# A change to a kernel

A Trainium2 kernel in Tile for eight cores. Each change is traced through the code before it is run; then its result is given, and at the end why.

## The inputs

From the reference program:

~~~python
kernel_name = 'mk_adaln_d1_jaxref_r8_ed65a6'
_drawn_inputs = setup_float32
def setup_float32(seed: int=0):
    np.random.seed(seed)
    _w = jnp.asarray
    def _L0_attn_setup():
        import jax, jax.numpy as jnp
        import numpy as np
        H = 512
        D = H // 4
        key = jax.random.key(0)
        k1, k2, k3, k4, k5 = jax.random.split(key, 5)
        x = jax.random.normal(k1, (4, 512, H), dtype=jnp.float32)
        s_in = 1.0 / np.sqrt(H)
        Wqkv = jax.random.normal(k2, (H, 3 * D), dtype=jnp.float32) * s_in
        bqkv = jax.random.normal(k3, (3 * D,), dtype=jnp.float32) * 0.01
        Wo = jax.random.normal(k4, (D, H), dtype=jnp.float32) * (1.0 / np.sqrt(D))
        bo = jax.random.normal(k5, (H,), dtype=jnp.float32) * 0.01
        return {'x': x, 'Wqkv': Wqkv, 'bqkv': bqkv, 'Wo': Wo, 'bo': bo}
    _L0_attn_in = _L0_attn_setup()
    def _L0_ffn_setup():
        import jax, jax.numpy as jnp
        import numpy as np
        NUM_EXPERTS = 4
        HIDDEN = 512
        RANK = 8
        ALPHA = 8.0
        SCALE = ALPHA / RANK
        key = jax.random.key(0)
        ks = jax.random.split(key, 6)
        B, T, H, E, R = (4, 512, HIDDEN, NUM_EXPERTS, RANK)
        x = jax.random.normal(ks[0], (B, T, H), dtype=jnp.float32)
        W_up = jax.random.normal(ks[1], (H, H), dtype=jnp.float32) / np.sqrt(H)
        gate_w = jax.random.normal(ks[2], (E, H), dtype=jnp.float32) / np.sqrt(H)
        expert_bias = jnp.zeros((E,), dtype=jnp.float32)
        lora_A = jax.random.normal(ks[3], (E, R, H), dtype=jnp.float32) / np.sqrt(H)
        lora_B = jax.random.normal(ks[4], (E, H, R), dtype=jnp.float32) * 0.01
        return {'x': x, 'W_up': W_up, 'gate_w': gate_w, 'expert_bias': expert_bias, 'lora_A': lora_A, 'lora_B': lora_B}
    _L0_ffn_in = _L0_ffn_setup()
    _L0_c = _w((lambda *s: np.random.randn(*s).astype(np.float32) * 0.05)(4, 512))
    _L0_wmod = _w((lambda *s: np.random.randn(*s).astype(np.float32) * 0.05)(512, 6 * 512) * 512 ** (-0.5))
    _d = {'L0_attn_x': _L0_attn_in['x'], 'L0_attn_Wqkv': _L0_attn_in['Wqkv'], 'L0_attn_bqkv': _L0_attn_in['bqkv'], 'L0_attn_Wo': _L0_attn_in['Wo'], 'L0_attn_bo': _L0_attn_in['bo'], 'L0_ffn_W_up': _L0_ffn_in['W_up'], 'L0_ffn_gate_w': _L0_ffn_in['gate_w'], 'L0_ffn_expert_bias': _L0_ffn_in['expert_bias'], 'L0_ffn_lora_A': _L0_ffn_in['lora_A'], 'L0_ffn_lora_B': _L0_ffn_in['lora_B'], 'L0_c': _L0_c, 'L0_wmod': _L0_wmod}
    _x0 = _d['L0_attn_x']
    _d['L0_attn_x'] = jax.random.normal(jax.random.fold_in(jax.random.key(0), 1), (4, 512, 512), dtype=_x0.dtype)
    del _x0
    return _d
def setup_float32(seed=0):
    import zlib
    import numpy as np
    out = dict(_drawn_inputs(seed))
    spreads = {'L0_ffn_expert_bias': (0.0, 0.8)}
    factors = {'L0_attn_Wqkv': 2.671,
     'L0_attn_bqkv': 8.0,
     'L0_attn_Wo': 2.689,
     'L0_attn_bo': 8.0,
     'L0_ffn_gate_w': 8.0,
     'L0_ffn_lora_A': 8.0,
     'L0_ffn_lora_B': 8.0}
    for name, (base, spread) in spreads.items():
        noise = np.random.default_rng([zlib.crc32(name.encode()), seed]).standard_normal(out[name].shape)
        drawn = base * np.exp(spread * noise) if base else spread * noise
        out[name] = jnp.asarray(drawn.astype(out[name].dtype))
    for name, factor in factors.items():
        out[name] = (out[name] * factor).astype(out[name].dtype)
    return out
def setup_inputs():
    return {k: jnp.asarray(v).astype(jnp.bfloat16) for k, v in setup_float32(0).items()}
~~~

## The kernel

This version passes the check below.

~~~python
import concourse.bass as bass
import concourse.tile as tile
from concourse import mybir
from concourse.masks import make_identity
from concourse.libnrt import (
    PhysicalAddress,
    get_dma_mask_from_physical,
    logical_to_physical_core_id,
)
BF = mybir.dt.bfloat16
HF = mybir.dt.float16
F32 = mybir.dt.float32
U32 = mybir.dt.uint32
AF = mybir.ActivationFunctionType
OP = mybir.AluOpType
AX = mybir.AxisListType
ET = mybir.EngineType
P = 128
H = 512
EPS = 1e-5
ZS = 1.0 / 32.0
def input_shard_spec():
    b = ("core_a", "core_b")
    return {
        "L0_attn_x": (b, None, None),
        "L0_wmod": (None, ("core_a", "core_b", "hbm")),
    }
GROUPS = [[(1, 2, 3), (4, 5, 6, 7)], [(1,), (2,), (3,), (4, 5, 6, 7)]]
def kernel(tc, ins, outs):
    nc = tc.nc
    ins = {k: v[:] for k, v in ins.items()}
    out = outs[0][:].flatten_outer_dims()
    with (
        tc.sbuf_pool(name="const", bufs=1) as cp,
        tc.sbuf_pool(name="work", bufs=2) as wp,
        tc.psum_pool(name="pwarm", bufs=1) as pw,
        tc.psum_pool(name="pmm", bufs=7) as pp,
    ):
        stage = [
            [cp.tile([P, H], BF, name=f"st{t}_{r}") for r in range(1, 8)]
            for t in range(2)
        ]
        every = cp.tile([1, 8, 384], HF, name="every")
        shared = [every[:]] + [s[:] for row in stage for s in row]
        with tc.collective(
            replica_groups=[list(range(8))], shared_outs=shared, sems=7
        ) as cc:
            with tc.manual_schedule():
                body(tc, nc, ins, out, cp, wp, pw, pp, every, stage, cc)
def body(tc, nc, ins, out, cp, wp, pw, pp, every, stage, cc):
    V, S, G, T, D = nc.vector, nc.scalar, nc.gpsimd, nc.tensor, nc.sync
    def ps(name, shape=(P, H), dt=F32):
        return pp.tile(list(shape), dt, name="mm")
    c_sb = cp.tile([P, 4, 4], BF, name="c_sb")
    D.dma_start(out=c_sb[:], in_=ins["L0_c"].rearrange("b (p k) -> p b k", k=4))
    x_sb = cp.tile([P, 4, H], BF, name="x_sb")
    x = ins["L0_attn_x"][0]
    wm = cp.tile([P, 4, 384], BF, name="wm")
    for t in range(4):
        if t == 2:
            D.dma_start(
                out=wm[:], in_=ins["L0_wmod"].rearrange("(p k) n -> p k n", k=4)
            )
        D.dma_start(out=x_sb[:, t, :], in_=x[t * P : (t + 1) * P, :])
    wqkv = cp.tile([P, 4, 384], BF, name="wqkv")
    D.dma_start(
        out=wqkv[:], in_=ins["L0_attn_Wqkv"].rearrange("(p k) n -> p k n", k=4)
    )
    bq3 = cp.tile([3, P], BF, name="bq3")
    D.dma_start(out=bq3[:], in_=ins["L0_attn_bqkv"].rearrange("(k p) -> k p", p=P))
    wo = cp.tile([P, H], BF, name="wo")
    D.dma_start(out=wo[:], in_=ins["L0_attn_Wo"])
    bo = cp.tile([P, 4], BF, name="bo")
    D.dma_start(out=bo[:], in_=ins["L0_attn_bo"].rearrange("(p q) -> p q", q=4))
    ga36 = cp.tile([36, H], BF, name="ga36")
    D.dma_start(out=ga36[0:32, :], in_=ins["L0_ffn_lora_A"].flatten_outer_dims())
    D.dma_start(out=ga36[32:36, :], in_=ins["L0_ffn_gate_w"])
    wup = cp.tile([P, 4, H], BF, name="wup")
    D.dma_start(out=wup[:], in_=ins["L0_ffn_W_up"].rearrange("(p q) h -> p q h", q=4))
    lb = cp.tile([P, 4, 4, 8], BF, name="lb")
    D.dma_start(
        out=lb[:], in_=ins["L0_ffn_lora_B"].rearrange("e (p q) r -> p e q r", q=4)
    )
    row40 = cp.tile([1, 40], BF, name="row40")
    V.memset(row40[:], 0.0)
    V.memset(row40[:, 36:40], -3.0e38)
    D.dma_start(
        out=row40[:, 32:36], in_=ins["L0_ffn_expert_bias"].rearrange("(o c) -> o c", o=1)
    )
    S.preload_act_table_set("natural_log_exp_and_others")
    warm = cp.tile([P, H], HF, name="warm")
    V.memset(warm[:], 0.0)
    ident = cp.tile([P, P], HF, name="ident")
    make_identity(nc, ident[:])
    ones = cp.tile([P, P], HF, name="ones")
    V.memset(ones[:], 1.0)
    epst = cp.tile([P, 1], F32, name="epst")
    V.memset(epst[:], EPS)
    eidx = cp.tile([P, 4, 8], F32, name="eidx")
    for e in range(4):
        V.memset(eidx[:, e, :], float(e))
    one1 = ones[0:1, 0:1]
    orow = ones[0:1, :]
    wps = pw.tile([P, H], F32, name="wps")
    def dummy(n, cols=H):
        for _ in range(n):
            T.matmul(
                wps[:, 0:cols], warm[:, 0:P], warm[:, 0:cols], start=True, stop=True
            )
    dummy(4)
    half = T.partition_id() % 2
    dummy(4)
    xh = cp.tile([P, 4, H], HF, name="xh")
    xT = cp.tile([P, 4, H], HF, name="xT")
    mv = cp.tile([P, 4, 2], F32, name="mv")
    rs = cp.tile([P, 4], F32, name="rs")
    nm = cp.tile([P, 1], F32, name="nm")
    sts = [cp.tile([P, 6], F32, name=f"st{t}") for t in range(4)]
    def stats(t):
        V.bn_stats(sts[t][:], x_sb[:, t, :])
    def aggr(t):
        V.bn_aggr(mv[:, t, :], sts[t][:])
    def rstd(t):
        l = wp.tile([P, 2], F32, name="l1")
        S.activation(l[:], mv[:, t : t + 2, 1], AF.Ln, bias=epst[:])
        S.activation(rs[:, t : t + 2], l[:], AF.Exp, scale=-0.5)
    def norm(t):
        V.tensor_scalar(
            xh[:, t, :], x_sb[:, t, :], mv[:, t, 0:1], rs[:, t : t + 1],
            op0=OP.subtract, op1=OP.mult,
        )
    def ln_tr(t):
        tp = ps("tp", (P, 4, P), HF)
        for q in range(4):
            T.transpose(
                tp[:, q, :],
                xh[:, t, :].rearrange("p (n q) -> p q n", q=4)[:, q, :],
                ident[:],
            )
        return tp
    def ln_out(eng, t, tp):
        o = xT[:, :, t * P : (t + 1) * P]
        if eng is S:
            S.copy(o, tp[:])
        else:
            V.tensor_copy(o, tp[:])
    sg = cp.tile([P, 4, 4], F32, name="sg")
    S.activation(sg[:], c_sb[:], AF.Exp, scale=-1.0)
    V.tensor_scalar_add(sg[:], sg[:], 1.0)
    stats(0)
    V.reciprocal(sg[:], sg[:])
    sc = cp.tile([P, 4, 2, 4], HF, name="sc")
    for d in range(2):
        G.tensor_mul(sc[:, :, d, :], c_sb[:], sg[:])
    stats(1)
    mps = ps("mps", (8, 384))
    sc8 = sc[:].rearrange("p b d k -> p (b d) k")
    for k in range(4):
        T.matmul(mps[:], sc8[:, :, k], wm[:, k, :], start=(k == 0), stop=(k == 3))
    aggr(0)
    aggr(1)
    rstd(0)
    V.scalar_tensor_tensor(
        nm[:], mv[:, 1, 0:1], -1.0, rs[:, 1:2], op0=OP.mult, op1=OP.mult
    )
    norm(0)
    S.activation(xh[:, 1, :], x_sb[:, 1, :], AF.Identity, scale=rs[:, 1:2], bias=nm[:])
    stats(2)
    stats(3)
    mine = cp.tile([8, 384], HF, name="mine")
    S.copy(mine[:], mps[:])
    n = cc.remote_dma_broadcast_einops(
        every[:], mine[:], remote_sem=cc.sems[0], rearrange="R (S p) f -> S p R f"
    )
    tp0 = ln_tr(0)
    dummy(2)
    tp1 = ln_tr(1)
    ln_out(S, 0, tp0)
    aggr(2)
    aggr(3)
    rstd(2)
    ln_out(S, 1, tp1)
    dummy(2)
    aT = cp.tile([P, 4, 36], HF, name="aT")
    aps = ps("a", (P, 4, 36))
    for k in range(4):
        T.matmul(
            aps[:, k, :], ga36[:].rearrange("p (n k) -> p k n", k=4)[:, k, :],
            ident[0:36, 0:36], start=True, stop=True,
        )
    dummy(3)
    norm(2)
    norm(3)
    tp2 = ln_tr(2)
    tp3 = ln_tr(3)
    ln_out(S, 2, tp2)
    ln_out(V, 3, tp3)
    S.copy(aT[:], aps[:])
    cc.wait_inc(cc.sems[0], n, acquire=[every[:]])
    ev = every[:].rearrange("b r f -> b (r f)")
    mp = ps("mp", (P, 6, 4))
    def mod_cols(j):
        w = ev[:, j * H : (j + 1) * H].rearrange("b (n q) -> b q n", q=4)
        for q in range(4):
            T.matmul(mp[:, j, q : q + 1], w[:, q, :], one1, start=True, stop=True)
    mod_cols(1)
    mod_cols(0)
    ca1 = cp.tile([P, 4], F32, name="ca1")
    V.tensor_scalar_add(ca1[:], mp[:, 1, :], 1.0)
    sa16 = cp.tile([P, 4], HF, name="sa16")
    V.tensor_copy(sa16[:], mp[:, 0, :])
    mod_cols(2)
    mod_cols(5)
    wq = cp.tile([P, 4, 384], HF, name="wq")
    for k in range(4):
        if k == 2:
            S.activation(wq[:, k, :], wqkv[:, k, :], AF.Copy, scale=ca1[:, k : k + 1])
        else:
            V.tensor_scalar_mul(wq[:, k, :], wqkv[:, k, :], ca1[:, k : k + 1])
    bps = ps("bps", (P, 3))
    T.matmul(bps[:], bq3[:], ident[0:3, 0:3], start=True, stop=False)
    for j in range(3):
        for k in range(4):
            T.matmul(
                bps[:, j : j + 1], wqkv[:, k, j * P : (j + 1) * P], sa16[:, k : k + 1],
                start=False, stop=(j == 2 and k == 3),
            )
    cbps = ps("cbps")
    T.matmul(cbps[:], orow, ev[:, 4 * H : 5 * H], start=True, stop=True)
    cb = cp.tile([P, H], HF, name="cb")
    S.activation(cb[:], cbps[:], AF.Identity, bias=1.0)
    gm = cp.tile([P, 2, 4], F32, name="gm")
    gs = cp.tile([P, 2, 4], F32, name="gs")
    g16 = cp.tile([P, 4], HF, name="g16")
    bq = cp.tile([P, 2], F32, name="bq")
    bv = cp.tile([P, 1], HF, name="bv")
    V.tensor_copy(gm[:, 0, :], mp[:, 2, :])
    V.tensor_copy(gm[:, 1, :], mp[:, 5, :])
    V.tensor_copy(bq[:], bps[:, 0:2])
    V.tensor_scalar(gs[:], gm[:], 0.0, 0.5, op0=OP.is_ge, op1=OP.subtract)
    V.tensor_copy(bv[:], bps[:, 2:3])
    V.scalar_tensor_tensor(gm[:], gs[:], 2.0, gm[:], op0=OP.mult, op1=OP.mult)
    V.scalar_tensor_tensor(gm[:], gm[:], 0.25, gs[:], op0=OP.max, op1=OP.mult)
    V.tensor_scalar_mul(g16[:], gm[:, 0, :], 2.0)
    dgb = cp.tile([P, 4, P], HF, name="dgb")
    for q in range(4):
        G.tensor_scalar(
            dgb[:, q, :], ident[:], gm[:, 1, q : q + 1], 2.0, op0=OP.mult, op1=OP.mult
        )
    lbq = cp.tile([P, 4, 4, 8], BF, name="lbq")
    G.tensor_copy(lbq[:].rearrange("p q e r -> p e q r"), lb[:])
    bog = cp.tile([P, 4], HF, name="bog")
    korder = (0, 1, 3, 2)
    kT = cp.tile([P, H], HF, name="kT")
    qT = cp.tile([P, 256], HF, name="qT")
    qscale = float(1.0 / (128.0**0.5))
    def k_mm(j):
        kps = ps("kps", (P, 256))
        for i, k in enumerate(korder):
            T.matmul(
                kps[:], wq[:, k, P : 2 * P], xT[:, k, j * 256 : (j + 1) * 256],
                start=(i == 0), stop=(i == 3),
            )
        return kps
    def q_mm(t):
        qps = ps("qps", (P, P))
        for i, k in enumerate(korder):
            T.matmul(
                qps[:], wq[:, k, 0:P], xT[:, k, bass.ds(half * 256 + t * P, P)],
                start=(i == 0), stop=(i == 3),
            )
        return qps
    ka = k_mm(0)
    S.activation(kT[:, 0:256], ka[:], AF.Identity, bias=bq[:, 1:2])
    kb = k_mm(1)
    V.tensor_scalar_add(kT[:, 256:512], kb[:], bq[:, 1:2])
    q0 = q_mm(0)
    bqs = cp.tile([P, 1], F32, name="bqs")
    S.mul(bqs[:], bq[:, 0:1], qscale)
    S.activation(qT[:, 0:P], q0[:], AF.Identity, bias=bqs[:], scale=qscale)
    V.tensor_mul(bog[:], g16[:], bo[:])
    q1 = q_mm(1)
    tt = [dict() for _ in range(2)]
    def scores(t):
        d = tt[t]
        d["s"] = ps("s")
        T.matmul(d["s"][:], qT[:, t * P : (t + 1) * P], kT[:], start=True, stop=True)
    def rmax(t):
        d = tt[t]
        d["nmx"] = wp.tile([P, 1], F32, name="nmx")
        V.tensor_reduce(d["nmx"][:], d["s"][:], axis=AX.X, op=OP.max, negate=True)
    def expo(t):
        d = tt[t]
        d["pr"] = wp.tile([P, H], HF, name="pr")
        d["zs"] = wp.tile([P, 1], F32, name="zs")
        S.activation(
            d["pr"][:], d["s"][:], AF.Exp, bias=d["nmx"][:], accum_out=d["zs"][:]
        )
    wuT = cp.tile([P, 4, H], HF, name="wuT")
    bT = cp.tile([32, H], HF, name="bT")
    def w_bT():
        b = ps("b", (32, 4, P))
        for q in range(4):
            T.matmul(
                b[:, q, :], lbq[:, q].rearrange("p e r -> p (e r)"), dgb[:, q, :],
                start=True, stop=True,
            )
        S.copy(bT[:].rearrange("p (n q) -> p q n", q=4), b[:])
    def w_up(k, eng):
        w = ps("w", (P, 4, P))
        for q in range(4):
            T.matmul(
                w[:, q, :],
                wup[:, q, :].rearrange("p (n k) -> p k n", k=4)[:, k, :],
                dgb[:, q, :], start=True, stop=True,
            )
        o = wuT[:, k, :].rearrange("p (n q) -> p q n", q=4)
        if eng is S:
            S.copy(o, w[:])
        else:
            eng.tensor_copy(o, w[:])
    def zprep(t):
        d = tt[t]
        z = wp.tile([P, 4], F32, name="z")
        d["z"] = z
        z16 = wp.tile([P, 1], HF, name="z16")
        G.tensor_scalar_mul(z16[:], d["zs"][:], ZS)
        G.tensor_copy(z[:, 0:1], z16[:])
        d["dz"] = wp.tile([P, P], HF, name="dz")
        d["dy"] = wp.tile([P, P], HF, name="dy")
        G.tensor_scalar_mul(d["dz"][:], ident[:], z[:, 0:1])
    def zprep2(t):
        d = tt[t]
        z = d["z"]
        V.reciprocal(z[:, 1:2], z[:, 0:1])
        V.scalar_tensor_tensor(
            z[:, 2:3], z[:, 0:1], EPS, z[:, 0:1], op0=OP.mult, op1=OP.mult
        )
        G.tensor_scalar_mul(d["dy"][:], ident[:], z[:, 1:2])
    def ptr_(t):
        d = tt[t]
        tp = ps("tp", (P, 4, P), HF)
        for k in range(4):
            T.transpose(tp[:, k, :], d["pr"][:, k * P : (k + 1) * P], ident[:])
        d["pT"] = wp.tile([P, 4, P], HF, name="pT")
        V.tensor_copy(d["pT"][:], tp[:])
    def o_mm(t):
        d = tt[t]
        d["o"] = ps("o", (P, P))
        for k in range(4):
            T.matmul(
                d["o"][:], v[:, k, :], d["pT"][:, k, :], start=(k == 0), stop=(k == 3)
            )
    def o_out(t):
        d = tt[t]
        d["oT"] = wp.tile([P, P], HF, name="oT")
        V.tensor_scalar_mul(d["oT"][:], d["o"][:], ZS)
    def a_x(t):
        d = tt[t]
        d["a"] = ps("a")
        T.matmul(
            d["a"][:], d["dz"][:], x_sb[:, bass.ds(half * 2 + t, 1), :],
            start=True, stop=False,
        )
        T.matmul(d["a"][:], d["dz"][:], rc[:], start=False, stop=False)
    def a_o(t):
        d = tt[t]
        T.matmul(d["a"][:], d["oT"][:], wog[:], start=False, stop=True)
    def bn(t):
        d = tt[t]
        d["st"] = wp.tile([P, 6], F32, name="st2")
        V.bn_stats(d["st"][:], d["a"][:])
    def ln2r(t):
        d = tt[t]
        d["m2"] = m2 = wp.tile([P, 2], F32, name="m2")
        V.bn_aggr(m2[:], d["st"][:])
        l2 = wp.tile([P, 1], F32, name="l2")
        d["r2"] = wp.tile([P, 1], F32, name="r2")
        S.activation(l2[:], m2[:, 1:2], AF.Ln, bias=d["z"][:, 2:3])
        S.activation(d["r2"][:], l2[:], AF.Exp, scale=-0.5)
    def ln2x(t):
        d = tt[t]
        d["xs"] = wp.tile([P, H], HF, name="xs")
        V.scalar_tensor_tensor(
            d["xs"][:], d["a"][:], d["m2"][:, 0:1], cb[:], op0=OP.subtract, op1=OP.mult
        )
        d["dr"] = wp.tile([P, P], HF, name="dr")
        V.tensor_scalar_mul(d["dr"][:], ident[:], d["r2"][:])
    def xcopy(t):
        d = tt[t]
        d["xc"] = wp.tile([P, H], HF, name="xc")
        S.copy(d["xc"][:], d["a"][:])
    def h_sb(t):
        d = tt[t]
        sbv = ev[:, 3 * H : 4 * H].rearrange("b (n k) -> b k n", k=4)
        d["h"] = [ps("h", (P, 2, P)) for _ in range(2)]
        for k in range(4):
            T.matmul(
                d["h"][k // 2][:, k % 2, :], sbv[:, k, :], orow,
                start=(k % 2 == 0), stop=False,
            )
    def h_mm(t):
        d = tt[t]
        xk = d["xs"][:].rearrange("p (n k) -> p k n", k=4)
        d["h2"] = wp.tile([P, 4, P], HF, name="h2")
        for k in range(4):
            T.matmul(
                d["h"][k // 2][:, k % 2, :], xk[:, k, :], d["dr"][:],
                start=False, stop=(k % 2 == 1),
            )
    def h_out(t):
        d = tt[t]
        V.tensor_copy(d["h2"][:, 0:2, :], d["h"][0][:])
        S.copy(d["h2"][:, 2:4, :], d["h"][1][:])
    def z_mm(t):
        d = tt[t]
        d["zp"] = zp = ps("zp", (P, 40))
        T.matmul(zp[:], orow, row40[:], start=True, stop=False)
        for k in range(4):
            T.matmul(
                zp[:, 0:36], d["h2"][:, k, :], aT[:, k, :], start=False, stop=(k == 3)
            )
    def f_mm(t):
        d = tt[t]
        d["f"] = f = [ps("f", (P, 256)) for _ in range(2)]
        for k in range(4):
            for j in range(2):
                T.matmul(
                    f[j][:], d["h2"][:, k, :], wuT[:, k, j * 256 : (j + 1) * 256],
                    start=(k == 0), stop=False,
                )
        for j in range(2):
            T.matmul(
                f[j][:], d["dy"][:], d["xc"][:, j * 256 : (j + 1) * 256],
                start=False, stop=False,
            )
    def route(t):
        d = tt[t]
        zp = d["zp"]
        m8 = wp.tile([P, 8], F32, name="m8")
        i8 = wp.tile([P, 8], U32, name="i8")
        V.max(m8[:], zp[:, 32:40])
        V.max_index(i8[:], m8[:], zp[:, 32:40])
        fi = wp.tile([P, 1], F32, name="fi")
        V.tensor_copy(fi[:], i8[:, 0:1])
        d["zm"] = zm = wp.tile([P, 32], HF, name="zm")
        V.scalar_tensor_tensor(
            zm[:], eidx[:].rearrange("p e r -> p (e r)"), fi[:], zp[:, 0:32],
            op0=OP.is_equal, op1=OP.mult,
        )
    def lora(t):
        d = tt[t]
        tpz = ps("tpz", (32, P), HF)
        T.transpose(tpz[:], d["zm"][:], ident[:])
        zT = wp.tile([32, P], HF, name="zT")
        V.tensor_copy(zT[:], tpz[:])
        for j in range(2):
            T.matmul(
                d["f"][j][:], zT[:], bT[:, j * 256 : (j + 1) * 256],
                start=False, stop=True,
            )
        y = wp.tile([P, H], BF, name="y")
        S.copy(y[:, 0:256], d["f"][0][:])
        V.tensor_copy(y[:, 256:512], d["f"][1][:])
        gather(tc, nc, cc, t, y, stage[t], out)
    scores(0)
    S.activation(qT[:, P:256], q1[:], AF.Identity, bias=bqs[:], scale=qscale)
    gaps = ps("gaps", (P, 4, P))
    for q in range(4):
        T.matmul(
            gaps[:, q, :], g16[:, q : q + 1].broadcast_to([P, P]), ident[:],
            start=True, stop=True,
        )
    vps = ps("vps", (P, 4, P))
    for t in range(4):
        for k in range(4):
            T.matmul(
                vps[:, t, :], xT[:, k, t * P : (t + 1) * P], wq[:, k, 256:384],
                start=(k == 0), stop=(k == 3),
            )
    scores(1)
    rmax(0)
    expo(0)
    zprep(0)
    wog = cp.tile([P, H], HF, name="wog")
    wogv = wog[:].rearrange("p (n q) -> p q n", q=4)
    V.tensor_tensor(
        wogv, wo[:].rearrange("p (n q) -> p q n", q=4), gaps[:], op=OP.mult
    )
    rmax(1)
    v = cp.tile([P, 4, P], HF, name="v")
    S.copy(v[:], vps[:])
    expo(1)
    zprep(1)
    w_up(0, S)
    rcps = ps("rcps", (P, 4, P))
    for q in range(4):
        T.matmul(
            rcps[:, q, :], bv[:].broadcast_to([P, P]), wogv[:, q, :],
            start=True, stop=False,
        )
        T.matmul(
            rcps[:, q, :], bog[:, q : q + 1].broadcast_to([P, P]), ident[:],
            start=False, stop=True,
        )
    rc = cp.tile([P, H], HF, name="rc")
    S.copy(rc[:].rearrange("p (n q) -> p q n", q=4), rcps[:])
    ptr_(0)
    zprep2(0)
    w_up(1, S)
    o_mm(0)
    o_out(0)
    a_x(0)
    ptr_(1)
    a_o(0)
    o_mm(1)
    bn(0)
    o_out(1)
    zprep2(1)
    ln2r(0)
    a_x(1)
    a_o(1)
    w_up(2, S)
    ln2x(0)
    xcopy(0)
    bn(1)
    h_sb(0)
    w_up(3, S)
    h_mm(0)
    h_out(0)
    ln2r(1)
    w_bT()
    z_mm(0)
    f_mm(0)
    ln2x(1)
    xcopy(1)
    route(0)
    h_sb(1)
    h_mm(1)
    h_out(1)
    z_mm(1)
    lora(0)
    f_mm(1)
    route(1)
    lora(1)
def gather(tc, nc, cc, t, y, stage, out):
    def phys(arm, r):
        return logical_to_physical_core_id(
            arm.logical - arm.logical % 8 + r, arm.node_id_4
        )
    groups = GROUPS[t]
    sems = cc.sems[1:3] if t == 0 else cc.sems[3:7]
    engines = [ET.Pool, ET.SP] if t == 0 else [ET.Pool, ET.SP, ET.Activation]
    queues = [nc.sync] if t == 0 else [nc.sync, nc.scalar]
    for arm in tc.SwitchCoreId(engines, n=512):
        rank = arm.logical % 8
        dst = phys(arm, 0)
        if rank:
            pa = PhysicalAddress.from_phys(dst, node_id=arm.node_id_4)
            g = next(i for i, m in enumerate(groups) if rank in m)
            cc.remote_dma(
                stage[rank - 1][:],
                y[:],
                remote_sem=sems[g],
                pid=pa.pnc,
                routing_id=pa.rid,
                dma_engine_mask=get_dma_mask_from_physical(phys(arm, rank), dst),
            )
        else:
            nc.sync.dma_start(out=out[t * P : (t + 1) * P, :], in_=y[:])
            if t == 0:
                cc.wait_entry_barrier(synchronizes=[stage[0][:]])
            i = 0
            for g, members in enumerate(groups):
                n = sum(
                    get_dma_mask_from_physical(phys(arm, r), dst).bit_count()
                    for r in members
                )
                cc.wait_inc(sems[g], n, acquire=[stage[r - 1][:] for r in members])
                for r in members:
                    i += 1
                    row = (r * 2 + t) * P
                    queues[i % len(queues)].dma_start(
                        out=out[row : row + P, :], in_=stage[r - 1][:]
                    )
~~~

## The check

Each version is built for the chip and then run in the instruction-level simulator with its race detector on. The run must end, and the outputs must be finite and agree with the reference within bounds. A version can fail by a data race, a semaphore race, a deadlock, NaN or inf, wrong values, a read of memory that it has not written, or a refusal by the build. The simulator fills memory that was never written with NaN and refuses most reads of bytes that still belong to an earlier tile. Tile gives a tile its slot at its first write; tiles of one tag take their slots in the order in which the code first writes them, while other ready work may be reordered; a deadlock over slots is found when the kernel is built.

## Change 1, to the kernel above

~~~diff
--- before.py
+++ after.py
@@ -25,7 +25,6 @@
         "L0_attn_x": (b, None, None),
         "L0_wmod": (None, ("core_a", "core_b", "hbm")),
     }
-GROUPS = [[(1, 2, 3), (4, 5, 6, 7)], [(1,), (2,), (3,), (4, 5, 6, 7)]]
 def kernel(tc, ins, outs):
     nc = tc.nc
     ins = {k: v[:] for k, v in ins.items()}
@@ -36,14 +35,21 @@
         tc.psum_pool(name="pwarm", bufs=1) as pw,
         tc.psum_pool(name="pmm", bufs=7) as pp,
     ):
+        parts = [
+            [(1, 1, 0, H), (2, 2, 0, H), (4, 4, 0, H)],
+            [(1, 1, 0, H), (2, 2, 0, H), (4, 4, 0, H // 2), (4, 4, H // 2, H // 2)],
+        ]
         stage = [
-            [cp.tile([P, H], BF, name=f"st{t}_{r}") for r in range(1, 8)]
+            [
+                (r, n, c, w, cp.tile([P, n, w], BF, name=f"st{t}_{r}_{c}"))
+                for r, n, c, w in parts[t]
+            ]
             for t in range(2)
         ]
         every = cp.tile([1, 8, 384], HF, name="every")
-        shared = [every[:]] + [s[:] for row in stage for s in row]
+        shared = [every[:]] + [s[4][:] for row in stage for s in row]
         with tc.collective(
-            replica_groups=[list(range(8))], shared_outs=shared, sems=7
+            replica_groups=[list(range(8))], shared_outs=shared, sems=9
         ) as cc:
             with tc.manual_schedule():
                 body(tc, nc, ins, out, cp, wp, pw, pp, every, stage, cc)
@@ -114,7 +120,6 @@
     xT = cp.tile([P, 4, H], HF, name="xT")
     mv = cp.tile([P, 4, 2], F32, name="mv")
     rs = cp.tile([P, 4], F32, name="rs")
-    nm = cp.tile([P, 1], F32, name="nm")
     sts = [cp.tile([P, 6], F32, name=f"st{t}") for t in range(4)]
     def stats(t):
         V.bn_stats(sts[t][:], x_sb[:, t, :])
@@ -126,6 +131,11 @@
         S.activation(rs[:, t : t + 2], l[:], AF.Exp, scale=-0.5)
     def norm(t):
         V.tensor_scalar(
+            xh[:, t, :], x_sb[:, t, :], mv[:, t, 0:1], rs[:, t : t + 1],
+            op0=OP.subtract, op1=OP.mult,
+        )
+    def norm_pool(t):
+        G.tensor_scalar(
             xh[:, t, :], x_sb[:, t, :], mv[:, t, 0:1], rs[:, t : t + 1],
             op0=OP.subtract, op1=OP.mult,
         )
@@ -160,12 +170,9 @@
     aggr(0)
     aggr(1)
     rstd(0)
-    V.scalar_tensor_tensor(
-        nm[:], mv[:, 1, 0:1], -1.0, rs[:, 1:2], op0=OP.mult, op1=OP.mult
-    )
+    stats(2)
     norm(0)
-    S.activation(xh[:, 1, :], x_sb[:, 1, :], AF.Identity, scale=rs[:, 1:2], bias=nm[:])
-    stats(2)
+    norm_pool(1)
     stats(3)
     mine = cp.tile([8, 384], HF, name="mine")
     S.copy(mine[:], mps[:])
@@ -212,11 +219,15 @@
     mod_cols(2)
     mod_cols(5)
     wq = cp.tile([P, 4, 384], HF, name="wq")
+    for lo in (P, 0):
+        for k in range(4):
+            V.tensor_scalar_mul(
+                wq[:, k, lo : lo + P], wqkv[:, k, lo : lo + P], ca1[:, k : k + 1]
+            )
     for k in range(4):
-        if k == 2:
-            S.activation(wq[:, k, :], wqkv[:, k, :], AF.Copy, scale=ca1[:, k : k + 1])
-        else:
-            V.tensor_scalar_mul(wq[:, k, :], wqkv[:, k, :], ca1[:, k : k + 1])
+        S.activation(
+            wq[:, k, 256:384], wqkv[:, k, 256:384], AF.Copy, scale=ca1[:, k : k + 1]
+        )
     bps = ps("bps", (P, 3))
     T.matmul(bps[:], bq3[:], ident[0:3, 0:3], start=True, stop=False)
     for j in range(3):
@@ -225,10 +236,7 @@
                 bps[:, j : j + 1], wqkv[:, k, j * P : (j + 1) * P], sa16[:, k : k + 1],
                 start=False, stop=(j == 2 and k == 3),
             )
-    cbps = ps("cbps")
-    T.matmul(cbps[:], orow, ev[:, 4 * H : 5 * H], start=True, stop=True)
-    cb = cp.tile([P, H], HF, name="cb")
-    S.activation(cb[:], cbps[:], AF.Identity, bias=1.0)
+    dummy(2)
     gm = cp.tile([P, 2, 4], F32, name="gm")
     gs = cp.tile([P, 2, 4], F32, name="gs")
     g16 = cp.tile([P, 4], HF, name="g16")
@@ -250,7 +258,7 @@
     lbq = cp.tile([P, 4, 4, 8], BF, name="lbq")
     G.tensor_copy(lbq[:].rearrange("p q e r -> p e q r"), lb[:])
     bog = cp.tile([P, 4], HF, name="bog")
-    korder = (0, 1, 3, 2)
+    korder = (0, 1, 2, 3)
     kT = cp.tile([P, H], HF, name="kT")
     qT = cp.tile([P, 256], HF, name="qT")
     qscale = float(1.0 / (128.0**0.5))
@@ -280,6 +288,9 @@
     S.activation(qT[:, 0:P], q0[:], AF.Identity, bias=bqs[:], scale=qscale)
     V.tensor_mul(bog[:], g16[:], bo[:])
     q1 = q_mm(1)
+    cbps = ps("cbps")
+    T.matmul(cbps[:], orow, ev[:, 4 * H : 5 * H], start=True, stop=True)
+    cb = cp.tile([P, H], HF, name="cb")
     tt = [dict() for _ in range(2)]
     def scores(t):
         d = tt[t]
@@ -471,6 +482,8 @@
             gaps[:, q, :], g16[:, q : q + 1].broadcast_to([P, P]), ident[:],
             start=True, stop=True,
         )
+    scores(1)
+    w_up(0, G)
     vps = ps("vps", (P, 4, P))
     for t in range(4):
         for k in range(4):
@@ -478,8 +491,8 @@
                 vps[:, t, :], xT[:, k, t * P : (t + 1) * P], wq[:, k, 256:384],
                 start=(k == 0), stop=(k == 3),
             )
-    scores(1)
     rmax(0)
+    S.activation(cb[:], cbps[:], AF.Identity, bias=1.0)
     expo(0)
     zprep(0)
     wog = cp.tile([P, H], HF, name="wog")
@@ -492,7 +505,6 @@
     S.copy(v[:], vps[:])
     expo(1)
     zprep(1)
-    w_up(0, S)
     rcps = ps("rcps", (P, 4, P))
     for q in range(4):
         T.matmul(
@@ -507,7 +519,7 @@
     S.copy(rc[:].rearrange("p (n q) -> p q n", q=4), rcps[:])
     ptr_(0)
     zprep2(0)
-    w_up(1, S)
+    w_up(1, G)
     o_mm(0)
     o_out(0)
     a_x(0)
@@ -520,24 +532,24 @@
     ln2r(0)
     a_x(1)
     a_o(1)
-    w_up(2, S)
+    w_up(2, G)
     ln2x(0)
-    xcopy(0)
     bn(1)
     h_sb(0)
-    w_up(3, S)
+    w_up(3, G)
     h_mm(0)
     h_out(0)
+    xcopy(0)
     ln2r(1)
     w_bT()
     z_mm(0)
     f_mm(0)
     ln2x(1)
-    xcopy(1)
     route(0)
     h_sb(1)
     h_mm(1)
     h_out(1)
+    xcopy(1)
     z_mm(1)
     lora(0)
     f_mm(1)
@@ -548,38 +560,34 @@
         return logical_to_physical_core_id(
             arm.logical - arm.logical % 8 + r, arm.node_id_4
         )
-    groups = GROUPS[t]
-    sems = cc.sems[1:3] if t == 0 else cc.sems[3:7]
-    engines = [ET.Pool, ET.SP] if t == 0 else [ET.Pool, ET.SP, ET.Activation]
-    queues = [nc.sync] if t == 0 else [nc.sync, nc.scalar]
-    for arm in tc.SwitchCoreId(engines, n=512):
+    def mask(arm, r):
+        return get_dma_mask_from_physical(phys(arm, r), phys(arm, 0))
+    sems = cc.sems[2:5] if t == 0 else cc.sems[5:9]
+    local = cc.sems[1] if t == 0 else None
+    rows = out.rearrange("(r t p) c -> t p r c", t=2, p=P)[t]
+    for arm in tc.SwitchCoreId([ET.Pool, ET.SP], n=512):
         rank = arm.logical % 8
-        dst = phys(arm, 0)
         if rank:
-            pa = PhysicalAddress.from_phys(dst, node_id=arm.node_id_4)
-            g = next(i for i, m in enumerate(groups) if rank in m)
-            cc.remote_dma(
-                stage[rank - 1][:],
-                y[:],
-                remote_sem=sems[g],
-                pid=pa.pnc,
-                routing_id=pa.rid,
-                dma_engine_mask=get_dma_mask_from_physical(phys(arm, rank), dst),
-            )
+            pa = PhysicalAddress.from_phys(phys(arm, 0), node_id=arm.node_id_4)
+            m = mask(arm, rank)
+            for sem, (r, n, c, w, st) in zip(sems, stage):
+                if r <= rank < r + n:
+                    cc.remote_dma(
+                        st[:, rank - r, :],
+                        y[:, c : c + w],
+                        remote_sem=sem,
+                        local_sem=local,
+                        pid=pa.pnc,
+                        routing_id=pa.rid,
+                        dma_engine_mask=m,
+                    )
+            if local is not None:
+                cc.wait_inc(local, m.bit_count(), acquire_for_writing=[y[:]])
         else:
-            nc.sync.dma_start(out=out[t * P : (t + 1) * P, :], in_=y[:])
+            nc.sync.dma_start(out=rows[:, 0, :], in_=y[:])
             if t == 0:
-                cc.wait_entry_barrier(synchronizes=[stage[0][:]])
-            i = 0
-            for g, members in enumerate(groups):
-                n = sum(
-                    get_dma_mask_from_physical(phys(arm, r), dst).bit_count()
-                    for r in members
-                )
-                cc.wait_inc(sems[g], n, acquire=[stage[r - 1][:] for r in members])
-                for r in members:
-                    i += 1
-                    row = (r * 2 + t) * P
-                    queues[i % len(queues)].dma_start(
-                        out=out[row : row + P, :], in_=stage[r - 1][:]
-                    )
+                cc.wait_entry_barrier(synchronizes=[stage[0][4][:]])
+            for sem, (r, n, c, w, st) in zip(sems, stage):
+                total = sum(mask(arm, r + i).bit_count() for i in range(n))
+                cc.wait_inc(sem, total, acquire=[st[:]])
+                nc.sync.dma_start(out=rows[:, r : r + n, c : c + w], in_=st[:])
~~~

### Trace

1. The diff in order.
- `GROUPS` goes; `parts` describes stage tiles `[P, n, w]`; `sems` goes from 7 to 9.
- `nm` goes; `norm_pool` normalises tile 1 on gpsimd; `stats(2)` moves ahead of `norm(0)`.
- `wq` is built in column pieces, q and k on vector, v on scalar; `korder` becomes (0, 1, 2, 3).
- `cbps` and `cb` move after `q1`; their activation moves after `rmax(0)`; `dummy(2)` takes the old place (tag "wps", own pool).
- `scores(1)` moves ahead of `vps`. The four `w_up(k, S)` become `w_up(k, G)`, and the first one moves earlier. All use tag "mm" in PSUM.
- `xcopy(0)` and `xcopy(1)` move after `h_out`.
- `gather` is rewritten: `sems[2:5]`, `sems[5:9]`, `local = cc.sems[1]`, a view `rows`, and only Pool and SP in the switch.

2. Stage space and semaphores. In t=0 the parts hold 512 + 1024 + 2048 = 3584 bf16 elements, 7168 bytes per partition, equal to the seven old tiles of 1024 bytes. In t=1 they hold 512 + 1024 + 1024 + 1024 = 3584 again, so space is unchanged. `sems=9` gives indices 0 to 8: 0 for `every`, 1 local, 2 to 4 for three parts, 5 to 8 for four. No index is shared.

3. Counts in `gather`. For t=0, rank 1 meets `1 <= 1 < 2` only; rank 3 meets `2 <= 3 < 4`, writes `st[:, 1, :]`; rank 7 meets the third part, writes `st[:, 3, :]`. Each sender adds its mask's bit count, and the receiver waits for the sum over `r + i`, i in 0..n-1. For t=1, ranks 4 to 7 send twice, once on `sems[7]` and once on `sems[8]`, each with the same mask, and each wait sums four masks. Counts agree. The t=0 local wait uses `m.bit_count()` and one send per rank, so it is met too.

4. Output view. Row r*256 + t*128 + p equals the old `(r * 2 + t) * P + p`. `rows[:, 4:8, 0:256]` has shape [P, 4, 256], matching `st[:]`. Partition is dim 0 on the SBUF side. This closes.

5. `norm_pool(1)`. Does gpsimd touch PSUM here? `xh`, `x_sb`, `mv` and `rs` all come from `cp`, an SBUF pool. `aggr(1)` writes `mv[:, 1, :]` and `rstd(0)` writes `rs[:, 0:2]` before it. `nm` had no other reader. Legal.

6. `wq` pieces. `lo = 128` then `lo = 0` cover columns 0 to 255 for k = 0..3, and the scalar loop covers 256 to 383. Readers: `k_mm` uses 128:256, `q_mm` uses 0:128, `vps` uses 256:384. Every byte is written before its read.

7. `w_up(0, G)`. The body is `w = ps("w", (P, 4, P))`, four matmuls into `w[:, q, :]`, then `o = wuT[:, k, :]...` and `if eng is S: S.copy(o, w[:])`, `else: eng.tensor_copy(o, w[:])`. With `eng` equal to `G`, which is `nc.gpsimd`, the else arm runs: `G.tensor_copy(o, w[:])`. Which memory is `w`? `ps` returns `pp.tile(list(shape), dt, name="mm")`, and `pp` is `tc.psum_pool(name="pmm", bufs=7)`. So the source is a float32 PSUM tile of one 2 KiB bank.

8. Is that operand legal? The Trainium skill's page "PSUM — Partial Sum Buffer" says that GpSimd has no PSUM read or write port and that an operation of that engine with a PSUM operand is refused by the compiler's verifier. The call names the engine outright, not `nc.any`, so no rerouting to vector or scalar takes place. All four calls, k = 0, 1, 2, 3, take that arm on every core. The earlier gpsimd work does not set a precedent: `dgb` reads `ident` and `gm`, `lbq` reads `lb`, `zprep` reads `zs` and `ident`, all in SBUF.

9. Moved `cbps`. The tiles in first-write order are ka, kb, q0, q1, cbps, s0, gaps, s1, w0, vps. With seven slots, s1, w0 and vps can follow ka, kb and q0, all evacuated before `scores(0)` or alongside it. `cb` is written by the activation after `rmax(0)` and first read in `ln2x(0)`. No fault closes here.

10. Moved `xcopy(0)`. It now holds `a0` until after `h_out(0)`, whose scalar copy needs `h_mm(0)`. From a0 the order is a0, tp1, o1, a1, w2, h, h, w3. Would w3 have to wait for a0? By then tp1 and o1 are released by `pT` and `oT`, so slots exist if the free pool is used; a strict ring would put w3 on a0's slot and tie tensor to scalar in a cycle. Slots come from a free pool, which speaks against the cycle; at most it is a possible fault, and one met only when slots are scheduled.

11. Weighing. The gpsimd copy out of PSUM is certain on every schedule and concerns a single instruction's operand, so it stops the build before any run. The slot question of step 10 is only possible and depends on allocation. The gather rewrite and the split `wq` close. The forecast is a refusal by the build at `eng.tensor_copy(o, w[:])` with `eng` being gpsimd.

Verdict before the run: the build refuses it (chance of passing: 2 in 100).

### Result

The version was refused by the build.

~~~text
ValueError: I-374 (InstTensorCopy): ins[0], tensor 'mm_369', is in PSUM, which the Pool engine (nc.gpsimd) cannot read or write, and the compiler refuses it. Issue this instruction on nc.vector or nc.scalar, or give it a tensor in SBUF
~~~

## Why change 1 failed

Another version passed the same check. Against the failing version:

~~~diff
--- before.py
+++ after.py
@@ -483,7 +483,7 @@
             start=True, stop=True,
         )
     scores(1)
-    w_up(0, G)
+    w_up(0, S)
     vps = ps("vps", (P, 4, P))
     for t in range(4):
         for k in range(4):
@@ -519,7 +519,7 @@
     S.copy(rc[:].rearrange("p (n q) -> p q n", q=4), rcps[:])
     ptr_(0)
     zprep2(0)
-    w_up(1, G)
+    w_up(1, S)
     o_mm(0)
     o_out(0)
     a_x(0)
@@ -532,11 +532,11 @@
     ln2r(0)
     a_x(1)
     a_o(1)
-    w_up(2, G)
+    w_up(2, S)
     ln2x(0)
     bn(1)
     h_sb(0)
-    w_up(3, G)
+    w_up(3, S)
     h_mm(0)
     h_out(0)
     xcopy(0)
~~~

The fault is an operand in a memory that the engine cannot reach. `w_up` gets its matmul target from `ps("w", (P, 4, P))`, and `ps` allocates from `pp`, the `tc.psum_pool`. That tile is 4 × 128 fp32, 2048 bytes per partition, one PSUM bank. With `eng` equal to `G`, the test `if eng is S` fails and the `else` arm issues `eng.tensor_copy(o, w[:])` on `nc.gpsimd`. The message names exactly this: an `InstTensorCopy` whose `ins[0]`, `mm_369`, is in PSUM on the Pool engine. It does not say which of the four calls it is; likely it is `w_up(0, G)`, the first one written.

The deciding rule is in the message and in the Trainium skill's PSUM page: GpSimd has no path to PSUM, and an operation there with a PSUM operand is refused.

In the passing kernel the same `else` line stands, but every call passes `S`, so `S.copy(o, w[:])` moves the bank. The repair turns all four calls back to `S`. This is a cure: the copy then runs on ScalarE, which can read PSUM, and no Pool instruction touches PSUM.

On a chip. The build refuses this version, so no program exists and nothing reaches a chip.

The trace in hindsight. Steps 7 and 8 decided it: they followed `eng` into the `else` arm, followed `w` to `pp`, and applied the rule that GpSimd cannot reach PSUM. The recount agrees: 3584 elements and 7168 bytes for each row of stage tiles, semaphore indices 0 to 8, and `w3` as the eighth tile counted from `a0` in step 10.

Step 10 left a slot cycle open, resting on a guess about how slots are chosen. The passing version keeps the moved `xcopy(0)` and passes, so with the copies on `S` no such deadlock exists; with them on `G` it is not run. The same pass bears out, under the checker, the gather counts of step 3 and the moved `cbps` of step 9.

To carry over. When a change passes a different engine into a helper, follow that argument to every instruction it selects and find the pool behind each operand; a copy moved to gpsimd cannot have a PSUM tile as its source.
